# Propagation loop: three-part BF16 split of the chunk results before the transpose-and-sum matmuls, with uneven column chunks and new cross-engine handshakes

A Trainium2 kernel in raw Bass, reviewed for correctness before it was run.

## The reference

~~~python
import numpy as np
import jax
import jax.numpy as jnp
def _softmax(x, axis=-1):
    return jax.nn.softmax(x, axis=axis)
def _gelu(x):
    return jax.nn.gelu(x, approximate=True)
def _silu(x):
    return jax.nn.silu(x)
def _sigmoid(x):
    return jax.nn.sigmoid(x)
def _layernorm(x, axis=-1, eps=1e-05):
    m = jnp.mean(x, axis=axis, keepdims=True)
    v = jnp.var(x, axis=axis, keepdims=True)
    return (x - m) / jnp.sqrt(v + eps)
def _scatter_add(tgt, idx, src, axis=0):
    return tgt.at[idx].add(src)
def _segment_sum(src, seg, n):
    return jax.ops.segment_sum(src, seg, n)
kernel_name = 'mk_gnn_preln_d2_gnn_r32_451b53'
def setup_inputs(seed: int=0):
    np.random.seed(seed)
    _w = jnp.asarray
    def _rec_inputs():
        import jax
        import jax.numpy as jnp
        _gk = jax.random.key(seed)
        x = -0.0005121 + 1.001 * jax.random.normal(jax.random.fold_in(_gk, 1), (3125, 32), jnp.float32)
        src = jax.random.randint(jax.random.fold_in(_gk, 2), (100000,), 0, 3125, jnp.int32)
        dst = jnp.minimum((3125 * jax.random.uniform(jax.random.fold_in(_gk, 3), (100000,)) ** 2.0).astype(jnp.int32), 99999)
        _o = jnp.argsort(dst, stable=True)
        src = src[_o]
        dst = dst[_o]
        edge_attr_4 = 0.000398945 + 1.00003 * jax.random.normal(jax.random.fold_in(_gk, 11), (100000, 4), jnp.float32)
        return (x, src, dst, edge_attr_4)
    x, src, dst, edge_attr_4 = _rec_inputs()
    def _L0_gnn_setup():
        import jax, jax.numpy as jnp
        import numpy as np
        N_NODES = 3125
        N_EDGES = 50000
        IN_DIM = 32
        HID = 64
        OUT_DIM = 32
        EDGE_DIM = 4
        key = jax.random.key(seed)
        ks = jax.random.split(key, 12)
        x = jax.random.normal(ks[0], (N_NODES, IN_DIM), dtype=jnp.float32)
        edge_index = jax.random.randint(ks[1], (2, N_EDGES), 0, N_NODES, dtype=jnp.int32)
        edge_attr = jax.random.normal(ks[2], (N_EDGES, EDGE_DIM), dtype=jnp.float32)
        def lin(k, fan_in, fan_out):
            kw, kb = jax.random.split(k)
            bound = 1.0 / np.sqrt(fan_in)
            W = jax.random.uniform(kw, (fan_in, fan_out), minval=-bound, maxval=bound, dtype=jnp.float32)
            b = jax.random.uniform(kb, (fan_out,), minval=-bound, maxval=bound, dtype=jnp.float32)
            return (W, b)
        W1, b1 = lin(ks[3], 2 * IN_DIM, HID)
        W2, b2 = lin(ks[4], HID, 2 * HID)
        W3, b3 = lin(ks[5], 2 * HID, HID)
        W4, b4 = lin(ks[6], HID, OUT_DIM)
        return {'x': x, 'edge_index': edge_index, 'edge_attr': edge_attr, 'W1': W1, 'b1': b1, 'W2': W2, 'b2': b2, 'W3': W3, 'b3': b3, 'W4': W4, 'b4': b4}
    _L0_gnn_all = _L0_gnn_setup()
    _L0_gnn_in = {k: v for k, v in _L0_gnn_all.items() if k in ('W1', 'b1', 'W2', 'b2', 'W3', 'b3', 'W4', 'b4')}
    del _L0_gnn_all
    def _L1_gnn_setup():
        import jax, jax.numpy as jnp
        import numpy as np
        K = 10
        ALPHA = 0.1
        BETA = 0.9
        N_NODES = 3125
        N_EDGES = 50000
        D_FEAT = 32
        key = jax.random.key(seed)
        k1, k2 = jax.random.split(key)
        x = jax.random.normal(k1, (N_NODES, D_FEAT), dtype=jnp.float32)
        edge_index = jax.random.randint(k2, (2, N_EDGES), 0, N_NODES, dtype=jnp.int64)
        return {'x': x, 'edge_index': edge_index}
    _L1_gnn_all = _L1_gnn_setup()
    _L1_gnn_in = {k: v for k, v in _L1_gnn_all.items() if k in ()}
    del _L1_gnn_all
    return {'x': x, 'src': src, 'dst': dst, 'edge_attr_4': edge_attr_4, 'L0_gnn_W1': _L0_gnn_in['W1'], 'L0_gnn_b1': _L0_gnn_in['b1'], 'L0_gnn_W2': _L0_gnn_in['W2'], 'L0_gnn_b2': _L0_gnn_in['b2'], 'L0_gnn_W3': _L0_gnn_in['W3'], 'L0_gnn_b3': _L0_gnn_in['b3'], 'L0_gnn_W4': _L0_gnn_in['W4'], 'L0_gnn_b4': _L0_gnn_in['b4']}
def reference(x, src, dst, edge_attr_4, L0_gnn_W1, L0_gnn_b1, L0_gnn_W2, L0_gnn_b2, L0_gnn_W3, L0_gnn_b3, L0_gnn_W4, L0_gnn_b4):
    import jax
    import jax.numpy as jnp
    def _L0_gnn_ref(x, edge_index, edge_attr, W1, b1, W2, b2, W3, b3, W4, b4):
        import jax, jax.numpy as jnp
        import numpy as np
        N_NODES = 3125
        N_EDGES = 50000
        IN_DIM = 32
        HID = 64
        OUT_DIM = 32
        EDGE_DIM = 4
        j_idx = edge_index[0]
        i_idx = edge_index[1]
        x_j = x[j_idx]
        x_i = x[i_idx]
        msg = jnp.concatenate([x_i, x_j - x_i], axis=-1)
        h = jax.nn.relu(msg @ W1 + b1)
        h = jax.nn.relu(h @ W2 + b2)
        h = jax.nn.relu(h @ W3 + b3)
        m = h @ W4 + b4
        s = jax.ops.segment_sum(m, i_idx, num_segments=N_NODES)
        cnt = jax.ops.segment_sum(jnp.ones((m.shape[0],), m.dtype), i_idx, num_segments=N_NODES)
        return s / jnp.maximum(cnt, 1.0)[:, None]
    def _L1_gnn_ref(x, edge_index):
        import jax, jax.numpy as jnp
        import numpy as np
        K = 10
        ALPHA = 0.1
        BETA = 0.9
        N_NODES = 3125
        N_EDGES = 50000
        D_FEAT = 32
        n = x.shape[0]
        row, col = (edge_index[0], edge_index[1])
        ones = jnp.ones(row.shape[0], dtype=x.dtype)
        deg = jax.ops.segment_sum(ones, row, num_segments=n)
        deg = jnp.maximum(deg, jnp.asarray(1.0, x.dtype))
        w = jax.lax.rsqrt(deg[row] * deg[col])
        h = x
        out = h
        for _ in range(K):
            msg = w[:, None] * out[col]
            out = jax.ops.segment_sum(msg, row, num_segments=n)
            out = out * BETA + h * ALPHA
        gamma = BETA ** K + ALPHA * sum((BETA ** i for i in range(K)))
        return out / jnp.asarray(gamma, x.dtype)
    edge_index = jnp.stack([src, dst])
    h = jnp.maximum(_layernorm(x, axis=-1), 0.0)
    x = x + _L0_gnn_ref(h, edge_index, edge_attr_4, L0_gnn_W1, L0_gnn_b1, L0_gnn_W2, L0_gnn_b2, L0_gnn_W3, L0_gnn_b3, L0_gnn_W4, L0_gnn_b4)
    h = jnp.maximum(_layernorm(x, axis=-1), 0.0)
    x = x + _L1_gnn_ref(h, edge_index)
    return x
_drawn_inputs = setup_inputs
def setup_inputs(seed=0):
    import zlib
    import numpy as np
    out = dict(_drawn_inputs(seed))
    spreads = {}
    factors = {'L0_gnn_W1': 4.294, 'L0_gnn_b1': 8.0, 'L0_gnn_b2': 4.484}
    for name, (base, spread) in spreads.items():
        noise = np.random.default_rng([zlib.crc32(name.encode()), seed]).standard_normal(out[name].shape)
        drawn = base * np.exp(spread * noise) if base else spread * noise
        out[name] = jnp.asarray(drawn.astype(out[name].dtype))
    for name, factor in factors.items():
        out[name] = (out[name] * factor).astype(out[name].dtype)
    return out
~~~

## The kernel before

This version passed the check below.

Parts that the change does not touch are left out, as marked.

~~~python
import numpy as np
import concourse.bass as bass
from concourse import mybir
from contextlib import ExitStack
F32 = mybir.dt.float32
BF16 = mybir.dt.bfloat16
F16 = mybir.dt.float16
I32 = mybir.dt.int32
I16 = mybir.dt.int16
ALU = mybir.AluOpType
ACT = mybir.ActivationFunctionType
AX = mybir.AxisListType
NODES, EDGES, FEAT, HID, HID2 = 3125, 100000, 32, 64, 128
P = 128
BLOCKS = -(-NODES // P)
LASTN = NODES - (BLOCKS - 1) * P
HI = BLOCKS
TILES = 4
BATCH = TILES * P
BATCHES = -(-EDGES // BATCH)
TAIL = EDGES - (BATCHES - 1) * BATCH
GB = BATCHES - P
SPAN = 64
PSPAN = 20
PWIN, PARTS = 32, 3
PCOLS = PSPAN * HI
SLOTS = 4
PROWS = PARTS * PWIN
PAD_DST = 4095
CCOLS = -(-(NODES + PSPAN) * HI // 2) * 2
SCOLS = BLOCKS * P
ITERS, ALPHA, BETA = 10, 0.1, 0.9
GAMMA = float(np.float32(BETA ** ITERS + ALPHA * sum(BETA ** i for i in range(ITERS))))
EPS = 1e-5
CHUNK = 512
CHUNKS = -(-NODES // CHUNK)
SCANS = 4
SCAN = -(-NODES * BLOCKS // ((ITERS - 2) * SCANS) // 2) * 2
assert SCAN * (ITERS - 2) * SCANS <= CCOLS
def build(nc, x, src, dst, W1, b1, W2, b2, W3, b3, W4, b4, out):
    V, A, T, G = nc.vector, nc.scalar, nc.tensor, nc.gpsimd
    ctx = ExitStack()
    with ctx:
        def sb(name, shape, dt):
            return ctx.enter_context(nc.sbuf_tensor(name, shape, dt))
        def sem(name):
            return ctx.enter_context(nc.semaphore(name))
        def dram(name, shape, dt):
            return nc.dram_tensor(name, shape, dt, kind="Internal").ap()
        TABC = 8
# ... lines 51 to 59 left out
        C = sb("C", [P, CCOLS], BF16)
# ... lines 61 to 106 left out
        r = Region(work[:, :])
        stage = [r.take(P * HI // 2).bitcast(BF16) for _ in range(2)]
        maxima = stage[1][:, 0:SCAN]
        mrow = stage[1].bitcast(F32)[0:1, 1400:1400 + P + 1]
        ycur = stage[0].bitcast(F32)[:, 0:BLOCKS * FEAT].rearrange("p (b f) -> p b f", f=FEAT)
        ygat = stage[0].bitcast(F32)[:, 800:800 + TILES * FEAT]
        ylo = stage[0].bitcast(F32)[:, 1000:1000 + TILES * P].rearrange("p (j n) -> p j n", j=TILES)
        yexp = stage[1].bitcast(F32)[:, 0:HI * FEAT].rearrange("p (a f) -> p a f", f=FEAT)
        zrow = stage[1].bitcast(F32)[0:1, 1088:1600]
        yhi = stage[1].bitcast(F32)[:, 800:800 + TILES * HI].rearrange("p (j n) -> p j n", j=TILES)
        x1 = r.take(BLOCKS * FEAT).rearrange("p (b f) -> p b f", f=FEAT)
        hg = r.take(BLOCKS * FEAT).rearrange("p (b f) -> p b f", f=FEAT)
        ah = r.take(BLOCKS * FEAT).rearrange("p (b f) -> p b f", f=FEAT)
        TMPF = r.at
        osb = [r.take(CHUNK)[0:3 * FEAT] for _ in range(2)]
        r = Region(sT[:, :])
        y3 = [r.take(BLOCKS * 3 * FEAT // 2).bitcast(BF16).rearrange("p (b k f) -> p b k f", k=3, f=FEAT) for _ in range(2)]
        yv = r.take(4 * FEAT).rearrange("p (b f) -> p b f", f=FEAT)
        yr = r.take(4 * FEAT).rearrange("p (b f) -> p b f", f=FEAT)
        sum3 = r.take(FEAT)
        TAILF = SCOLS + 9 * 1024
        T0 = CCOLS - 2 * TAILF
        T1 = CCOLS - 2 * 4 * 2 * BATCH
        r = Region(C[:, T0:T0 + 2 * TAILF].bitcast(F32))
        def batches(dt):
            return r.take(2 * BATCH).bitcast(dt).rearrange("p (c e) -> p c e", c=2)
        hT = r.take(SCOLS)[0:FEAT + 1, :]
        dN, sN, aN = (batches(I32) for _ in range(3))
        relF, keyF, floF, srcf, dclF = (batches(F32) for _ in range(5))
        fhi = srcf
        pqr = batches(F32)
        r = Region(sT[:, :])
        xc, sq, hn, x_sb = (r.take(BLOCKS * FEAT).rearrange("p (b f) -> p b f", f=FEAT) for _ in range(4))
# ... lines 140 to 143 left out
        w1b = r.take(HID)[0:FEAT]
        b3f = r.take(TILES * HID).rearrange("p (j n) -> p j n", j=TILES)[0:96]
        ident = r.take(P)
        relN = r.take(BATCH).bitcast(I16).rearrange("p (c e) -> p c e", c=2)
# ... lines 148 to 154 left out
        psum = ctx.enter_context(nc.psum_tensor("psum", [P, 8, 512], F32))
        banks = [psum[:, n, :] for n in range(8)]
        H1, H2, H3, CP = banks[0:2], banks[2], banks[3], banks[6:8]
        SEG, DEG = psum[:, 4, 0:SPAN], psum[:, 5, 0:HI]
# ... lines 159 to 173 left out
        s_pq1 = sem("s_pq1")
        s_b3, s_b3p = sem("s_b3"), sem("s_b3p")
        ohT_made, ohS_made = sem("ohT_made"), sem("ohS_made")
        ohC_made = [sem(f"ohC_made{u}") for u in range(2)]
        cp_done = [sem(f"cp_done{u}") for u in range(2)]
        cp_added = [sem(f"cp_added{u}") for u in range(2)]
        h1_done, h1_out = sem("h1_done"), sem("h1_out")
        h2_done, h2_out, h3_done, h3_out = sem("h2_done"), sem("h2_out"), sem("h3_done"), sem("h3_out")
        seg_done, seg_added = sem("seg_done"), sem("seg_added")
        s_gen, flag_set, turns, edges_done = sem("s_gen"), sem("flag_set"), sem("turns"), sem("edges_done")
        scanned, s_max, s_max2, flag2_set, turns2 = sem("scanned"), sem("s_max"), sem("s_max2"), sem("flag2_set"), sem("turns2")
        s_x1pad, s_x1, s_res, s_out, s_out2 = sem("s_x1pad"), sem("s_x1"), sem("s_res"), sem("s_out"), sem("s_out2")
        staged, turned, turn_a, turn_d = sem("staged"), sem("turned"), sem("turn_a"), sem("turn_d")
        m_done, m_read, ones_set = sem("m_done"), sem("m_read"), sem("ones_set")
        v2, sd2, dmx, sdd = sem("v2"), sem("sd2"), sem("dmx"), sem("sdd")
        y_set, o_done, o_out, r_done, y_made = sem("y_set"), sem("o_done"), sem("o_out"), sem("r_done"), sem("y_made")
        y_step, gathers_begun = sem("y_step"), sem("gathers_begun")
        y2_step, landed_gen = sem("y2_step"), sem("landed_gen")
        landed_y = [sem(f"landed_y{k}") for k in range(3)]
        NP, NW, NC = (-(-NODES // n) for n in (PWIN, SPAN, PSPAN))
        LOADS = 3 * 16
        PSTEP, SSTEP, CSTEP = 16 + 3, 4, 4
        P_AT = LOADS + 2
        MLP_AT = P_AT + NP * PSTEP
        S_AT = MLP_AT + 6
        K_AT = S_AT + NW * SSTEP
        C_AT = K_AT + 8
        TURNS = C_AT + NC * CSTEP
        GCOL = 13
        Y_LOADS = 2 * 16
        YT_AT = Y_LOADS + 4
        YTURNS = YT_AT + 2 * TILES
        PASS = 16 + 1 + BATCHES * YTURNS + 1
# ... lines 207 to 213 left out
        SPLIT = [(0, 5), (5, 10), (10, 18), (18, HI)]
        TD = 2 * 5
        psum_b = psum[:, :, :].bitcast(BF16)
        bankb = [b[:, :].bitcast(BF16) for b in banks]
        MB = 15
        def later(i, n):
            return not (isinstance(i, int) and i < n)
        def turned_cols(w, lo, n):
            return C[:, bass.ds(w * NODES + lo, n)]
        FILLS = [("hT", n) for n in range(7)] + [("src", c) for c in range(2)] + [("pq", n) for n in range(7)] + \
                [(a, c) for a in ("rel", "lo", "hi", "key", "dcol") for c in range(2)]
        PQ_DONE = FILLS.index(("pq", 6)) + 1
        SRC_DONE = FILLS.index(("src", 1)) + 1
        PRE = len(FILLS)
        NAT = {"src": srcf, "lo": floF, "hi": fhi, "key": keyF, "rel": relF, "dcol": dclF}
        def groups(n):
            return range(4 * n, min(4 * n + 4, BLOCKS))
        def part(n, k):
            return pq[:, :, 4 * n:4 * n + len(groups(n)), k, :]
        def by_half(buf, k):
# ... lines 234 to 236 left out
        def _(sp):
            xv = x[0:(BLOCKS - 1) * P, :].rearrange("(b p) f -> p b f", p=P)
            sp.dma_start(x_sb[:, 0:BLOCKS - 1, :], xv).then_inc(s_x, 16)
            sp.wait_ge(s_pads, 3)
            sp.dma_start(x_sb[0:LASTN, BLOCKS - 1, :], x[(BLOCKS - 1) * P:NODES, :]).then_inc(s_x, 16)
            full = (BATCHES - 1 - P)
            for nat, e in ((dN, dst), (sN, src)):
# ... lines 244 to 281 left out
            def edges():
# ... lines 283 to 289 left out
                for i in range(BATCHES - SLOTS, BATCHES):
                    load(i, i % 2, (i + 2) % SLOTS if i + 2 < BATCHES else None)
            def edges_general():
                sp.wait_ge(s_gen, 32)
# ... lines 294 to 303 left out
                        sp.wait_ge(turns, at + P_AT + w * PSTEP)
                        sp.dma_start(pw[:, 0, 0, :], p_tab[bass.ds(w * PWIN, PWIN), :].rearrange("r (k f) -> k r f", k=PARTS)).then_inc(turns, 16)
            general(sp, edges, edges_general)
            sp.wait_ge(s_x1pad, 1)
            sp.dma_start(x1[:, 0:BLOCKS - 1, :], xv).then_inc(s_x1, 16)
            sp.dma_start(x1[0:LASTN, BLOCKS - 1, :], x[(BLOCKS - 1) * P:NODES, :]).then_inc(s_x1, 16)
            sp.wait_ge(s_max, 1)
            sp.dma_start(max_d.rearrange("(n o) -> n o", o=1), roff[:, 0:1]).then_inc(s_max2, 16)
            sp.wait_ge(s_max2, 16)
            sp.dma_start(mrow[:, 1:P + 1], max_d.rearrange("(o n) -> o n", o=1)).then_inc(s_max2, 16)
            for n in range(CHUNKS):
                sp.wait_ge(s_res, n + 1)
                lo, hi = 4 * n, min(4 * n + 4, BLOCKS)
                if hi < BLOCKS:
                    sp.dma_start(out[lo * P:hi * P, :].rearrange("(b p) f -> p b f", p=P), ycur[:, lo:hi, :]).then_inc(s_out, 16)
                else:
                    sp.dma_start(out[lo * P:NODES, :], ycur[0:LASTN, lo, :]).then_inc(s_out, 16)
            sp.wait_ge(s_out, 16 * CHUNKS)
            sp.wait_ge(flag2_set, 1)
            large = sp.value_load(flags[0:1, 1:2], min_val=0, max_val=1)
            with sp.If(large > 0):
                with sp.Fori(0, ITERS + 1) as t:
                    sp.wait_ge(turns2, t * PASS + 1)
                    sp.dma_start(y_tab.rearrange("(b p) f -> p b f", p=P), ycur).then_inc(turns2, 16)
                    with sp.Fori(0, BATCHES) as i:
                        at = t * PASS + 17 + i * YTURNS + 1
                        sp.wait_ge(turns2, at)
                        sp.dma_start(gidx[:, 0, :], idx_d[:, bass.ds(TILES * i, TILES)]).then_inc(turns2, 16)
                        sp.wait_ge(turns2, at + 16)
                        sp.dma_start(gidx[:, 1, :], dcol_d[:, bass.ds(TILES * i, TILES)]).then_inc(turns2, 16)
                sp.wait_ge(turns2, (ITERS + 1) * PASS + 1)
                sp.dma_start(out[0:(BLOCKS - 1) * P, :].rearrange("(b p) f -> p b f", p=P), ycur[:, 0:BLOCKS - 1, :]).then_inc(s_out2, 16)
                sp.dma_start(out[(BLOCKS - 1) * P:NODES, :], ycur[0:LASTN, BLOCKS - 1, :]).then_inc(s_out2, 16)
                sp.wait_ge(s_out2, 32)
        @block.gpsimd
        def _(g):
            G.iota(iota_c[:, :], [[1, PCOLS]], base=0, channel_multiplier=0, allow_small_or_imprecise_dtypes=True).then_inc(s_const, 1)
            G.iota(iota_l[:, :], [[1, P]], base=0, channel_multiplier=0, allow_small_or_imprecise_dtypes=True).then_inc(s_const, 1)
            G.iota(iota_s[:, :], [[1, SPAN]], base=0, channel_multiplier=0, allow_small_or_imprecise_dtypes=True).then_inc(s_const, 1)
            G.iota(pcol[:, :], [[1, 1]], base=0, channel_multiplier=1, allow_small_or_imprecise_dtypes=True).then_inc(s_const, 1)
            for k in range(PARTS):
                g.wait_ge(s_const, 4 + k)
                G.iota(pmod[k * PWIN:(k + 1) * PWIN, :], [[1, 1]], base=0, channel_multiplier=1, allow_small_or_imprecise_dtypes=True).then_inc(s_const, 1)
            g.wait_ge(s_const, 7)
            G.memset(ident[:, :], 0.0).then_inc(s_const, 1)
# ... lines 349 to 395 left out
        def _(act):
# ... lines 397 to 404 left out
            for k in range(PARTS):
                act.dma_start(b3f[32 * k:32 * k + 1, :, :], b3.rearrange("(o n) -> o n", o=1).unsqueeze(1).to_broadcast([1, TILES, HID])).then_inc(s_w, 16)
            act.wait_ge(s_var, 1)
            A.activation(stats[:, 2, :], stats[:, 1, :], ACT.Sqrt).then_inc(s_std, 1)
            def second_part(n):
                k = len(groups(n))
                act.wait_ge(s_pqr, n + 1)
                A.activation(part(n, 1), by_half(pqr[:, n % 2, :], k), ACT.Copy).then_inc(s_pq1, 1)
            for f, (what, n) in enumerate(FILLS):
                act.wait_ge(s_fill, f + 1)
                bank = banks[f % 8]
                if what == "hT":
                    w = len(groups(n)) * P
                    A.activation(hT[0:FEAT, n * 512:n * 512 + w], bank[0:FEAT, 0:w], ACT.Copy).then_inc(s_evac, 1)
                elif what == "pq":
                    k = len(groups(n))
                    A.activation(part(n, 0), by_half(bank, k), ACT.Copy).then_inc(s_evac, 1)
                    if n:
                        second_part(n - 1)
                    if n == 6:
                        second_part(n)
                else:
                    dest = {"src": idxt, "lo": locol, "hi": hicol, "key": key, "rel": relcol, "dcol": dcolt}[what]
                    gc = P if n == 0 else GB
                    A.activation(dest[:, n * P:n * P + gc, :].rearrange("p g j -> p j g"),
                                 bank[:, :].rearrange("p (j g) -> p j g", j=TILES)[:, :, 0:gc], ACT.Copy).then_inc(s_evac, 1)
            def stage1(i, s):
                act.wait_ge(h1_done, i + 1)
# ... lines 433 to 445 left out
            def counts_out(i, u):
                act.wait_ge(cp_done[u], i + 1)
                if later(i, 1):
                    act.wait_ge(cp_added[u], i)
                A.activation(cst[:, u, :], CP[u][:, 0:PCOLS], ACT.Copy).then_inc(cst_made[u], 1)
            def step(i, s):
                stage1(i, s)
# ... lines 453 to 473 left out
            act.wait_ge(s_clear0, 1)
            act.wait_ge(s_b3p, 1)
            act.wait_ge(s_gen, 32)
            A.activation(C[:, T1:CCOLS].bitcast(F32), C[:, 0:CCOLS - T1].bitcast(F32), ACT.Copy).then_inc(s_clear, 1)
            general(act, edges, edges_general)
            act.wait_ge(edges_done, 1)
            def turn_out(w, s, k):
                act.wait_ge(turned, w + 1)
                for f in (2, 3):
                    lo, hi = SPLIT[f][0] * P, min(SPLIT[f][1] * P, NODES)
                    ins = A.activation(turned_cols(w, lo, hi - lo)[0:k, :], bankb[4 * s + f][0:k, 0:hi - lo], ACT.Copy)
                ins.then_inc(turn_a, 1)
            act.wait_ge(dmx, 1)
            A.activation(droot, deg, ACT.Sqrt).then_inc(sdd, 1)
            act.wait_ge(v2, 1)
            A.activation(stats[:, 2, :], stats[:, 1, :], ACT.Sqrt).then_inc(sd2, 1)
            with act.Fori(0, BLOCKS // 2) as m:
                for s in range(2):
                    turn_out(2 * m + s, s, P)
            turn_out(BLOCKS - 1, 0, LASTN)
            def chunk_out(t, n, par):
                q = CHUNKS * t + n
                w = min(CHUNK, NODES - n * CHUNK)
                act.wait_ge(o_done, q + 1)
                if not isinstance(t, int) or q >= 2:
                    act.wait_ge(r_done, q - 1)
                A.activation(osb[par][:, 0:w], banks[par][0:3 * FEAT, 0:w], ACT.Copy).then_inc(o_out, 1)
            act.wait_ge(turn_d, BLOCKS)
            for n in range(CHUNKS):
                chunk_out(0, n, n % 2)
            with act.Fori(0, (ITERS - 2) // 2) as m:
                for u in range(2):
                    for n in range(CHUNKS):
                        chunk_out(2 * m + 1 + u, n, (1 + u + n) % 2)
            for n in range(CHUNKS):
                chunk_out(ITERS - 1, n, (ITERS - 1 + n) % 2)
            act.wait_ge(flag2_set, 1)
            large = act.value_load(flags[0:1, 1:2], min_val=0, max_val=1)
            with act.If(large > 0):
# ... lines 513 to 515 left out
        def _(dve):
# ... lines 517 to 521 left out
            def wide(ap):
                return ap.unsqueeze(2).to_broadcast([P, ap.shape[1], FEAT])
            def center(xin, xc, sq):
                link(V.tensor_reduce(stats[:, 0, :], xin, AX.X, ALU.add))
                link(V.tensor_scalar(stats[:, 1, :], stats[:, 0, :], 1.0 / FEAT, None, ALU.mult))
                link(V.tensor_tensor(xc, xin, wide(stats[:, 1, :]), ALU.subtract))
                link(V.tensor_tensor(sq, xc, xc, ALU.mult))
                link(V.tensor_reduce(stats[:, 0, :], sq, AX.X, ALU.add))
# ... lines 530 to 535 left out
            V.memset(w4s[:, FEAT:FEAT + 1], 0.0).then_inc(s_h3one, 1)
            V.memset(b3f, 0.0).then_inc(s_b3, 1)
            V.memset(ones3[:, :], 1.0).then_inc(s_h3one, 1)
            dve.wait_ge(s_h3one, 5)
# ... lines 540 to 543 left out
            dve.wait_ge(s_w, 16 * 12)
            V.tensor_tensor(wpq[0:FEAT, 0:HID], wpq[0:FEAT, 0:HID], w1b[:, :], ALU.subtract).then_inc(s_wpq, 1)
            dve.wait_ge(s_std, 1)
            link(V.reciprocal(stats[:, 3, :], stats[:, 2, :]))
# ... lines 548 to 575 left out
            def third_part(n):
                k = len(groups(n))
                dve.wait_ge(s_pq1, n + 1)
                V.tensor_tensor(part(n, 2), by_half(pqr[:, n % 2, :], k), part(n, 1), ALU.subtract).then_inc(s_pq2, 1)
            for n in range(7):
                k = len(groups(n))
                f = FILLS.index(("pq", n))
                dve.wait_ge(s_evac, f + 1)
                if n >= 2:
                    dve.wait_ge(s_pq2, n - 1)
                V.tensor_tensor(by_half(pqr[:, n % 2, :], k), by_half(banks[f % 8], k), part(n, 0), ALU.subtract).then_inc(s_pqr, 1)
                if n:
                    third_part(n - 1)
            third_part(6)
            dve.wait_ge(s_tab, 16)
            V.tensor_reduce(flags[:, 0:1], tab[:, :].rearrange("o (g c) -> o g c", c=TABC)[:, :, 3], AX.X, ALU.max).then_inc(flag_set, 1)
            for c in range(2):
                link(V.tensor_scalar(relF[:, c, :], dN[:, c, :], bmn[:, c:c + 1], None, ALU.subtract))
            V.memset(stats[:, 0, 0:1], 0.0).then_inc(s_idxN, 1)
            link(V.tensor_scalar(aN, sN, P - 1, None, ALU.bitwise_and))
            V.tensor_copy(floF, aN).then_inc(s_idxN, 1)
            dve.wait_ge(s_idxN, 3)
            link(V.tensor_scalar(aN, sN, 7, None, ALU.arith_shift_right))
            link(V.tensor_copy(fhi, aN))
            link(V.tensor_scalar(keyF, relN, float(HI), None, ALU.mult))
            V.tensor_tensor(keyF, keyF, fhi, ALU.add).then_inc(s_idxN, 1)
            V.tensor_scalar(dclF, dN, float(SCOLS - 1), None, ALU.min).then_inc(s_idxN, 1)
            rest = pqr[0:96, 0, 0:TILES * HID].rearrange("p (j n) -> p j n", j=TILES)
            link(V.tensor_copy(b3p[:, :, :], b3f))
            link(V.tensor_tensor(rest, b3f, b3p[:, :, :], ALU.subtract))
            for k in (1, 2):
                link(V.tensor_copy(b3p[32 * k:32 * k + 32, :, :], rest[32 * k:32 * k + 32]))
            link(V.tensor_tensor(rest[64:96], rest[64:96], b3p[64:96, :, :], ALU.subtract))
            V.tensor_copy(b3p[64:96, :, :], rest[64:96]).then_inc(s_b3p, 1)
            dve.wait_ge(s_evac, PRE)
            dve.wait_ge(s_gen, 32)
            V.memset(C[:, T0 + 2 * SCOLS:T1].bitcast(F32), 0.0).then_inc(s_clear, 1)
            dve.wait_ge(s_tables, 16 * 3)
            dve.wait_ge(s_rel, 32)
            dve.wait_ge(s_dcol, 16)
            V.memset(h3s[:, :, HID:HID + 1], 1.0).then_inc(s_h3one, 1)
            def onehots_p(i, s, loads):
                dve.wait_ge(rel_loaded[s], loads)
                if later(i, 2):
                    dve.wait_ge(h1_done, i - 1)
                V.tensor_scalar(ohT[:, s, :], relb[:, s, :], pmod[0:PROWS, 0:1], None, ALU.is_equal).then_inc(ohT_made, 1)
            def onehots_s(i, s):
                if later(i, 2):
                    dve.wait_ge(seg_done, i - 1)
                V.tensor_tensor(ohS[:, s, :, :], iota_s[:, :].unsqueeze(1).to_broadcast([P, TILES, SPAN]),
                                relcol[:, bass.ds(i, 1), :].rearrange("p o j -> p (o j)").unsqueeze(2).to_broadcast([P, TILES, SPAN]),
                                ALU.is_equal).then_inc(ohS_made, 1)
            def onehots_lo(i, s):
                if later(i, 2):
                    dve.wait_ge(cp_done[1], i - 1)
                V.tensor_tensor(ohL[:, s, :, :], iota_l[:, :].unsqueeze(1).to_broadcast([P, TILES, P]),
# ... lines 632 to 755 left out
            def copy_block(w, s, k):
                if later(w, 2):
                    dve.wait_ge(turned, w - 1)
                V.tensor_copy(stage[s][:, 0:k * HI], C[:, bass.ds(w * (P * HI), k * HI)]).then_inc(staged, 1)
            def turn_out(w, s, k):
                dve.wait_ge(turned, w + 1)
# ... lines 762 to 796 left out
            def split(y, res, dest):
                link(V.tensor_copy(dest[:, :, 0, :], y))
                link(V.tensor_tensor(res, y, dest[:, :, 0, :], ALU.subtract))
                link(V.tensor_copy(dest[:, :, 1, :], res))
                return V.tensor_tensor(dest[:, :, 2, :], res, dest[:, :, 1, :], ALU.subtract)
            for k in range(3):
                q = slice(k * FEAT, (k + 1) * FEAT)
                V.tensor_copy(sum3[q, :], identb[q, q]).then_inc(ones_set, 1)
            split(tmpf, tmpg, y3[0]).then_inc(y_set, 1)
            with dve.Fori(1, BLOCKS // 2 - 1) as m:
                for s in range(2):
                    copy_block(2 * m + 1 + s, 1 - s, P)
                    turn_out(2 * m + s, s, P)
            copy_block(BLOCKS - 2, 1, P)
            turn_out(BLOCKS - 3, 0, P)
            copy_block(BLOCKS - 1, 0, LASTN)
            turn_out(BLOCKS - 2, 1, P)
            turn_out(BLOCKS - 1, 0, LASTN)
            dve.wait_ge(turn_d, BLOCKS)
            dve.wait_ge(turned, BLOCKS)
            V.memset(maxima, 0.0).then_inc(scanned, 1)
            def new_y(t, n, par, src_par, last=False):
                q = CHUNKS * t + n
                lo, hi = 4 * n, min(4 * n + 4, BLOCKS)
                k = hi - lo
                rows = P if hi < BLOCKS else LASTN
                dve.wait_ge(r_done, q + 1)
                if last and n:
                    dve.wait_ge(s_res, n)
                rv = banks[2 + par][0:rows, 0:k * FEAT].rearrange("p (b f) -> p b f", f=FEAT)
                c = (cf if last else c1)[0:rows, lo:hi].unsqueeze(2).to_broadcast([rows, k, FEAT])
                yb, rb = yv[0:rows, 0:k, :], yr[0:rows, 0:k, :]
                done = [0]
                def step(ins):
                    done[0] += 1
                    ins.then_inc(y_step, 1)
                    dve.wait_ge(y_step, (5 * q if not last else 5 * CHUNKS * t + n) + done[0])
                step(V.tensor_tensor(yb, rv, c, ALU.mult))
                if last:
                    V.tensor_tensor(yb, yb, hg[0:rows, lo:hi, :], ALU.add).then_inc(y_made, 1)
                    dve.wait_ge(y_made, q + 1)
                    V.tensor_tensor(ycur[0:rows, lo:hi, :], x1[0:rows, lo:hi, :], yb, ALU.add).then_inc(s_res, 1)
                    return
                step(V.tensor_tensor(yb, yb, ah[0:rows, lo:hi, :], ALU.add))
                dest = y3[1 - src_par][0:rows, lo:hi]
                step(V.tensor_copy(dest[:, :, 0, :], yb))
                step(V.tensor_tensor(rb, yb, dest[:, :, 0, :], ALU.subtract))
                step(V.tensor_copy(dest[:, :, 1, :], rb))
                V.tensor_tensor(dest[:, :, 2, :], rb, dest[:, :, 1, :], ALU.subtract).then_inc(y_made, 1)
            for n in range(CHUNKS):
                new_y(0, n, n % 2, 0)
            with dve.Fori(0, (ITERS - 2) // 2) as m:
# ... lines 849 to 857 left out
            for n in range(CHUNKS):
                new_y(ITERS - 1, n, (ITERS - 1 + n) % 2, (ITERS - 1) % 2, last=True)
                if n == 2:
                    dve.wait_ge(s_max2, 32)
# ... lines 862 to 873 left out
                                    gidx[:, 3, :].unsqueeze(2).to_broadcast([P, TILES, P]), ALU.is_equal).then_inc(turns2, 1)
                    dve.wait_ge(turns2, at + 3)
                    V.tensor_tensor(yhi, iota_l[:, 0:HI].unsqueeze(1).to_broadcast([P, TILES, HI]),
                                    gidx[:, 2, :].unsqueeze(2).to_broadcast([P, TILES, HI]), ALU.is_equal).then_inc(turns2, 1)
                    for j in range(TILES):
                        dve.wait_ge(turns2, at + 4 + 2 * j)
                        V.tensor_tensor(yexp, yhi[:, j, :].unsqueeze(2).to_broadcast([P, HI, FEAT]),
                                        ygat[:, j * FEAT:(j + 1) * FEAT].unsqueeze(1).to_broadcast([P, HI, FEAT]), ALU.mult).then_inc(turns2, 1)
                dve.wait_ge(turns2, (t + 1) * PASS)
            dve.wait_ge(flag2_set, 1)
            large = dve.value_load(flags[0:1, 1:2], min_val=0, max_val=1)
            with dve.If(large > 0):
                dve.wait_ge(s_out, 16 * CHUNKS)
                sums = [psum[:, 0, 0:GCOL * FEAT].rearrange("p (b f) -> p b f", f=FEAT),
                        psum[:, 1, 0:(HI - GCOL) * FEAT].rearrange("p (b f) -> p b f", f=FEAT)]
                parts = [(sums[0], 0, GCOL), (sums[1], GCOL, HI)]
                link(V.memset(zrow, 0.0))
                link(V.memset(ycur, 1.0))
                link(V.memset(ycur[:, BLOCKS - 1, :], 0.0))
                link(V.memset(ycur[0:LASTN, BLOCKS - 1, :], 1.0))
                dve.sem_inc(turns2, 1)
                passes(0, 0, 0)
                for v, lo, hi in parts:
                    link(V.tensor_scalar(deg[:, lo:hi], v[:, :, 0], 1.0, None, ALU.max))
                V.memset(roff[:, :], 0.0).then_inc(dmx, 1)
# ... lines 899 to 902 left out
                link(V.tensor_tensor(ah, hg, wide(dinv), ALU.mult))
                link(V.tensor_scalar(ycur, ah, GAMMA / ALPHA, None, ALU.mult))
                V.tensor_scalar(ah, ah, GAMMA, None, ALU.mult).then_inc(turns2, 1)
                with dve.Fori(0, (ITERS - 1) // 3) as m:
                    for u in (1, 2, 3):
                        t = 3 * m + u
                        passes(t, u % 3, m + u // 3)
                        for v, lo, hi in parts:
                            V.tensor_tensor(ycur[:, lo:hi, :], v, wide(c1[:, lo:hi]), ALU.mult).then_inc(y2_step, 1)
                        dve.wait_ge(y2_step, 2 * t)
                        V.tensor_tensor(ycur, ycur, ah, ALU.add).then_inc(turns2, 1)
                passes(ITERS, ITERS % 3, ITERS // 3)
                for k, (v, lo, hi) in enumerate(parts):
                    link(V.tensor_tensor(ycur[:, lo:hi, :], v, wide(cf[:, lo:hi]), ALU.mult))
                link(V.tensor_tensor(ycur, ycur, hg, ALU.add))
                V.tensor_tensor(ycur, ycur, x1, ALU.add).then_inc(turns2, 1)
        @block.tensor
        def _(pe):
# ... lines 921 to 965 left out
            def stage2(i):
                pe.wait_ge(h1_out, i + 1)
                if later(i, 1):
                    pe.wait_ge(h2_out, i)
                T.matmul(H2, w2s[:, :], h1s, start=True, stop=True).then_inc(h2_done, 1)
            def stage3(i):
                pe.wait_ge(h2_out, i + 1)
# ... lines 973 to 1000 left out
            def edges():
                pe.wait_ge(s_b3p, 1)
                for i in range(SLOTS):
                    step(i, i % 2, i, 32 * (i // 2) + 32, 64)
# ... lines 1005 to 1009 left out
            def edges_general():
                pe.wait_ge(s_b3p, 1)
                with pe.Fori(0, BATCHES) as i:
                    at = i * TURNS + 1
                    pe.wait_ge(turns, at + LOADS)
                    pe.wait_ge(landed_gen, 64 * i + 64)
                    rows_q(H1[0], 0, True).then_inc(turns, 1)
                    with pe.Fori(0, NP) as w:
                        pe.wait_ge(turns, at + P_AT + w * PSTEP + 17)
                        T.matmul(H1[0][0:HID, :], pw[:, 0, 0, :], ohT[:, 0, :], start=False, stop=False, skip_group_check=True).then_inc(turns, 1)
                    pe.wait_ge(turns, at + MLP_AT + 1)
                    T.matmul(H2, w2s[:, :], h1s, start=True, stop=True).then_inc(turns, 1)
                    pe.wait_ge(turns, at + MLP_AT + 3)
                    third_layer().then_inc(turns, 1)
# ... lines 1024 to 1041 left out
            for b in range(BLOCKS):
                bank, k = (banks[6], b) if b < MB else (banks[7], b - MB)
                last = T.matmul(bank[:, k * (FEAT + 1):(k + 1) * (FEAT + 1)], sT[0:HID + 1, b * P:(b + 1) * P], w4s[:, :], start=True, stop=True)
            last.then_inc(m_done, 1)
            def turn(w, s, k):
                pe.wait_ge(staged, w + 1)
                if later(w, 2):
                    pe.wait_ge(turn_a, w - 1)
                    pe.wait_ge(turn_d, w - 1)
                v = stage[s].rearrange("p (t a) -> p t a", a=HI)
                for f, (lo, hi) in enumerate(SPLIT):
                    for a in range(lo, hi):
# ... lines 1054 to 1058 left out
            turn(1, 1, P)
            with pe.Fori(1, BLOCKS // 2) as m:
                for s in range(2):
                    turn(2 * m + s, s, P)
            turn(BLOCKS - 1, 0, LASTN)
            pe.wait_ge(turn_a, BLOCKS)
            pe.wait_ge(turn_d, BLOCKS)
            def gather_groups(t, n, par):
                q = CHUNKS * t + n
                pe.wait_ge(o_out, q + 1)
                if later(t, 1) or q >= 2:
                    pe.wait_ge(y_made, q - 1)
                for b in range(4 * n, min(4 * n + 4, BLOCKS)):
                    k = P if b < BLOCKS - 1 else LASTN
                    o = b - 4 * n
                    last = T.matmul(banks[2 + par][0:k, o * FEAT:(o + 1) * FEAT], osb[par][:, o * P:o * P + k], sum3[0:3 * FEAT, :],
                                    start=True, stop=True)
                last.then_inc(r_done, 1)
            def iteration(t, tp):
                for n in range(CHUNKS):
                    q = CHUNKS * t + n
                    par = (tp + n) % 2
                    w = min(CHUNK, NODES - n * CHUNK)
                    if later(t, 1) or q >= 2:
                        pe.wait_ge(o_out, q - 1)
                    for b in range(BLOCKS):
                        if n == 0 and b % 4 == 0 and later(t, 1):
                            pe.wait_ge(y_made, CHUNKS * (t - 1) + b // 4 + 1)
                        k = P if b < BLOCKS - 1 else LASTN
                        last = T.matmul(banks[par][0:3 * FEAT, 0:w], y3[tp][0:k, b, :, :].rearrange("p k f -> p (k f)"),
                                        C[0:k, b * NODES + n * CHUNK:b * NODES + n * CHUNK + w], start=b == 0, stop=b == BLOCKS - 1)
                        if b == 8 and (n > 0 or later(t, 1)):
                            if n > 0:
                                gather_groups(t, n - 1, 1 - par)
                            else:
                                gather_groups(t - 1, CHUNKS - 1, 1 - par)
                    last.then_inc(o_done, 1)
            pe.wait_ge(y_set, 1)
            pe.wait_ge(ones_set, 3)
            iteration(0, 0)
            with pe.Fori(0, (ITERS - 2) // 2) as m:
                iteration(2 * m + 1, 1)
                iteration(2 * m + 2, 0)
            iteration(ITERS - 1, (ITERS - 1) % 2)
            gather_groups(ITERS - 1, CHUNKS - 1, (ITERS + CHUNKS) % 2)
            pe.wait_ge(flag2_set, 1)
            large = pe.value_load(flags[0:1, 1:2], min_val=0, max_val=1)
            with pe.If(large > 0):
                with pe.Fori(0, ITERS + 1) as t:
                    pe.wait_ge(turns2, t * PASS + 1 + 16)
                    for k in range(2):
                        last = T.matmul(banks[k][:, :], ones1[:, :], zrow[0:1, :], start=True, stop=False, skip_group_check=True)
                    last.then_inc(turns2, 1)
                    with pe.Fori(0, BATCHES) as i:
                        at = t * PASS + 17 + i * YTURNS + 1 + YT_AT
                        for j in range(TILES):
                            pe.wait_ge(turns2, at + 2 * j + 1)
                            for k, (lo, hi) in enumerate(((0, GCOL), (GCOL, HI))):
                                last = T.matmul(banks[k][:, 0:(hi - lo) * FEAT], ylo[:, j, :], yexp[:, lo:hi, :].rearrange("p a f -> p (a f)"),
                                                start=False, stop=False, skip_group_check=True)
                            last.then_inc(turns2, 1)
_INS = ["x", "src", "dst"] + [f"L0_gnn_{a}{n}" for n in range(1, 5) for a in "Wb"]
def kernel(**inputs):
# ... lines 1122 to 1125 left out
    for name in _INS:
        a = np.ascontiguousarray(inputs[name])
        arrays[f"in_{name}"] = a
        args.append(nc.dram_tensor(f"in_{name}", a.shape, mybir.dt.from_np(a.dtype), kind="ExternalInput").ap())
    result = nc.dram_tensor("out_0", (NODES, FEAT), F32, kind="ExternalOutput").ap()
# ... lines 1131 to 1133 left out
~~~

## The change

The ten propagation steps compute a 96-row FP32 product per column chunk, then transpose it and add its three 32-row parts on the tensor engine. The change replaces the FP32 transpose operand with three BF16 parts (high, middle, low). ScalarE and VectorE make these in turn, and three accumulating BF16 matmuls against a BF16 stacked identity recombine them. Chunks become 4, 4, 4, 4, 3, 3 and 3 blocks instead of six of 4 and a stub, and each gather moves to a later point in the next chunk so that the split has time to finish.

~~~diff
--- before.py
+++ after.py
@@ -31,10 +31,13 @@
 SCOLS = BLOCKS * P
 ITERS, ALPHA, BETA = 10, 0.1, 0.9
 GAMMA = float(np.float32(BETA ** ITERS + ALPHA * sum(BETA ** i for i in range(ITERS))))
 EPS = 1e-5
-CHUNK = 512
-CHUNKS = -(-NODES // CHUNK)
+FIRST = [0, 4, 8, 12, 16, 19, 22, BLOCKS]
+CHUNKS = len(FIRST) - 1
+GATHER_AT = [10, 14, 14, 14, 14 + 4, 18, 18]
+def columns(n):
+    return FIRST[n] * P, min(FIRST[n + 1] * P, NODES) - FIRST[n] * P
 SCANS = 4
 SCAN = -(-NODES * BLOCKS // ((ITERS - 2) * SCANS) // 2) * 2
 assert SCAN * (ITERS - 2) * SCANS <= CCOLS
 def build(nc, x, src, dst, W1, b1, W2, b2, W3, b3, W4, b4, out):
@@ -117,14 +120,15 @@
         x1 = r.take(BLOCKS * FEAT).rearrange("p (b f) -> p b f", f=FEAT)
         hg = r.take(BLOCKS * FEAT).rearrange("p (b f) -> p b f", f=FEAT)
         ah = r.take(BLOCKS * FEAT).rearrange("p (b f) -> p b f", f=FEAT)
         TMPF = r.at
-        osb = [r.take(CHUNK)[0:3 * FEAT] for _ in range(2)]
+        osb = [r.take(3 * 512 // 2).bitcast(BF16).rearrange("p (k n) -> p k n", k=3)[0:3 * FEAT] for _ in range(2)]
+        rest = stage[0].bitcast(F32)[0:3 * FEAT, 800:800 + 512]
         r = Region(sT[:, :])
         y3 = [r.take(BLOCKS * 3 * FEAT // 2).bitcast(BF16).rearrange("p (b k f) -> p b k f", k=3, f=FEAT) for _ in range(2)]
         yv = r.take(4 * FEAT).rearrange("p (b f) -> p b f", f=FEAT)
         yr = r.take(4 * FEAT).rearrange("p (b f) -> p b f", f=FEAT)
-        sum3 = r.take(FEAT)
+        sum3 = r.take(FEAT // 2).bitcast(BF16)
         TAILF = SCOLS + 9 * 1024
         T0 = CCOLS - 2 * TAILF
         T1 = CCOLS - 2 * 4 * 2 * BATCH
         r = Region(C[:, T0:T0 + 2 * TAILF].bitcast(F32))
@@ -185,8 +189,9 @@
         s_x1pad, s_x1, s_res, s_out, s_out2 = sem("s_x1pad"), sem("s_x1"), sem("s_res"), sem("s_out"), sem("s_out2")
         staged, turned, turn_a, turn_d = sem("staged"), sem("turned"), sem("turn_a"), sem("turn_d")
         m_done, m_read, ones_set = sem("m_done"), sem("m_read"), sem("ones_set")
         v2, sd2, dmx, sdd = sem("v2"), sem("sd2"), sem("dmx"), sem("sdd")
+        o_hi, o_rest, o_mid = sem("o_hi"), sem("o_rest"), sem("o_mid")
         y_set, o_done, o_out, r_done, y_made = sem("y_set"), sem("o_done"), sem("o_out"), sem("r_done"), sem("y_made")
         y_step, gathers_begun = sem("y_step"), sem("gathers_begun")
         y2_step, landed_gen = sem("y2_step"), sem("landed_gen")
         landed_y = [sem(f"landed_y{k}") for k in range(3)]
@@ -312,14 +317,12 @@
             sp.wait_ge(s_max2, 16)
             sp.dma_start(mrow[:, 1:P + 1], max_d.rearrange("(o n) -> o n", o=1)).then_inc(s_max2, 16)
             for n in range(CHUNKS):
                 sp.wait_ge(s_res, n + 1)
-                lo, hi = 4 * n, min(4 * n + 4, BLOCKS)
-                if hi < BLOCKS:
-                    sp.dma_start(out[lo * P:hi * P, :].rearrange("(b p) f -> p b f", p=P), ycur[:, lo:hi, :]).then_inc(s_out, 16)
-                else:
-                    sp.dma_start(out[lo * P:NODES, :], ycur[0:LASTN, lo, :]).then_inc(s_out, 16)
-            sp.wait_ge(s_out, 16 * CHUNKS)
+                lo, hi = FIRST[n], min(FIRST[n + 1], BLOCKS - 1)
+                sp.dma_start(out[lo * P:hi * P, :].rearrange("(b p) f -> p b f", p=P), ycur[:, lo:hi, :]).then_inc(s_out, 16)
+            sp.dma_start(out[(BLOCKS - 1) * P:NODES, :], ycur[0:LASTN, BLOCKS - 1, :]).then_inc(s_out, 16)
+            sp.wait_ge(s_out, 16 * (CHUNKS + 1))
             sp.wait_ge(flag2_set, 1)
             large = sp.value_load(flags[0:1, 1:2], min_val=0, max_val=1)
             with sp.If(large > 0):
                 with sp.Fori(0, ITERS + 1) as t:
@@ -492,13 +495,15 @@
                     turn_out(2 * m + s, s, P)
             turn_out(BLOCKS - 1, 0, LASTN)
             def chunk_out(t, n, par):
                 q = CHUNKS * t + n
-                w = min(CHUNK, NODES - n * CHUNK)
+                w = columns(n)[1]
                 act.wait_ge(o_done, q + 1)
-                if not isinstance(t, int) or q >= 2:
+                if later(t, 1) or q >= 2:
                     act.wait_ge(r_done, q - 1)
-                A.activation(osb[par][:, 0:w], banks[par][0:3 * FEAT, 0:w], ACT.Copy).then_inc(o_out, 1)
+                A.activation(osb[par][:, 0, 0:w], banks[par][0:3 * FEAT, 0:w], ACT.Copy).then_inc(o_hi, 1)
+                act.wait_ge(o_rest, q + 1)
+                A.activation(osb[par][:, 1, 0:w], rest[:, 0:w], ACT.Copy).then_inc(o_mid, 1)
             act.wait_ge(turn_d, BLOCKS)
             for n in range(CHUNKS):
                 chunk_out(0, n, n % 2)
             with act.Fori(0, (ITERS - 2) // 2) as m:
@@ -599,15 +604,15 @@
             link(V.tensor_copy(fhi, aN))
             link(V.tensor_scalar(keyF, relN, float(HI), None, ALU.mult))
             V.tensor_tensor(keyF, keyF, fhi, ALU.add).then_inc(s_idxN, 1)
             V.tensor_scalar(dclF, dN, float(SCOLS - 1), None, ALU.min).then_inc(s_idxN, 1)
-            rest = pqr[0:96, 0, 0:TILES * HID].rearrange("p (j n) -> p j n", j=TILES)
+            b3rest = pqr[0:96, 0, 0:TILES * HID].rearrange("p (j n) -> p j n", j=TILES)
             link(V.tensor_copy(b3p[:, :, :], b3f))
-            link(V.tensor_tensor(rest, b3f, b3p[:, :, :], ALU.subtract))
+            link(V.tensor_tensor(b3rest, b3f, b3p[:, :, :], ALU.subtract))
             for k in (1, 2):
-                link(V.tensor_copy(b3p[32 * k:32 * k + 32, :, :], rest[32 * k:32 * k + 32]))
-            link(V.tensor_tensor(rest[64:96], rest[64:96], b3p[64:96, :, :], ALU.subtract))
-            V.tensor_copy(b3p[64:96, :, :], rest[64:96]).then_inc(s_b3p, 1)
+                link(V.tensor_copy(b3p[32 * k:32 * k + 32, :, :], b3rest[32 * k:32 * k + 32]))
+            link(V.tensor_tensor(b3rest[64:96], b3rest[64:96], b3p[64:96, :, :], ALU.subtract))
+            V.tensor_copy(b3p[64:96, :, :], b3rest[64:96]).then_inc(s_b3p, 1)
             dve.wait_ge(s_evac, PRE)
             dve.wait_ge(s_gen, 32)
             V.memset(C[:, T0 + 2 * SCOLS:T1].bitcast(F32), 0.0).then_inc(s_clear, 1)
             dve.wait_ge(s_tables, 16 * 3)
@@ -814,13 +819,24 @@
             turn_out(BLOCKS - 1, 0, LASTN)
             dve.wait_ge(turn_d, BLOCKS)
             dve.wait_ge(turned, BLOCKS)
             V.memset(maxima, 0.0).then_inc(scanned, 1)
+            def chunk_out(t, n, par):
+                q = CHUNKS * t + n
+                w = columns(n)[1]
+                dve.wait_ge(o_hi, q + 1)
+                if later(t, 1) or q >= 1:
+                    dve.wait_ge(o_mid, q)
+                    dve.wait_ge(o_out, q)
+                V.tensor_tensor(rest[:, 0:w], banks[par][0:3 * FEAT, 0:w], osb[par][:, 0, 0:w], ALU.subtract).then_inc(o_rest, 1)
+                dve.wait_ge(o_mid, q + 1)
+                V.tensor_tensor(osb[par][:, 2, 0:w], rest[:, 0:w], osb[par][:, 1, 0:w], ALU.subtract).then_inc(o_out, 1)
             def new_y(t, n, par, src_par, last=False):
+                chunk_out(t, n, par)
                 q = CHUNKS * t + n
-                lo, hi = 4 * n, min(4 * n + 4, BLOCKS)
+                lo, hi = FIRST[n], FIRST[n + 1]
                 k = hi - lo
-                rows = P if hi < BLOCKS else LASTN
+                rows = P
                 dve.wait_ge(r_done, q + 1)
                 if last and n:
                     dve.wait_ge(s_res, n)
                 rv = banks[2 + par][0:rows, 0:k * FEAT].rearrange("p (b f) -> p b f", f=FEAT)
@@ -882,9 +898,9 @@
                 dve.wait_ge(turns2, (t + 1) * PASS)
             dve.wait_ge(flag2_set, 1)
             large = dve.value_load(flags[0:1, 1:2], min_val=0, max_val=1)
             with dve.If(large > 0):
-                dve.wait_ge(s_out, 16 * CHUNKS)
+                dve.wait_ge(s_out, 16 * (CHUNKS + 1))
                 sums = [psum[:, 0, 0:GCOL * FEAT].rearrange("p (b f) -> p b f", f=FEAT),
                         psum[:, 1, 0:(HI - GCOL) * FEAT].rearrange("p (b f) -> p b f", f=FEAT)]
                 parts = [(sums[0], 0, GCOL), (sums[1], GCOL, HI)]
                 link(V.memset(zrow, 0.0))
@@ -1067,28 +1083,29 @@
                 q = CHUNKS * t + n
                 pe.wait_ge(o_out, q + 1)
                 if later(t, 1) or q >= 2:
                     pe.wait_ge(y_made, q - 1)
-                for b in range(4 * n, min(4 * n + 4, BLOCKS)):
+                for b in range(FIRST[n], FIRST[n + 1]):
                     k = P if b < BLOCKS - 1 else LASTN
-                    o = b - 4 * n
-                    last = T.matmul(banks[2 + par][0:k, o * FEAT:(o + 1) * FEAT], osb[par][:, o * P:o * P + k], sum3[0:3 * FEAT, :],
-                                    start=True, stop=True)
+                    o = b - FIRST[n]
+                    for part in range(3):
+                        last = T.matmul(banks[2 + par][0:k, o * FEAT:(o + 1) * FEAT], osb[par][:, part, o * P:o * P + k], sum3[0:3 * FEAT, :],
+                                        start=part == 0, stop=part == 2)
                 last.then_inc(r_done, 1)
             def iteration(t, tp):
                 for n in range(CHUNKS):
                     q = CHUNKS * t + n
                     par = (tp + n) % 2
-                    w = min(CHUNK, NODES - n * CHUNK)
+                    at, w = columns(n)
                     if later(t, 1) or q >= 2:
-                        pe.wait_ge(o_out, q - 1)
+                        pe.wait_ge(o_rest, q - 1)
                     for b in range(BLOCKS):
-                        if n == 0 and b % 4 == 0 and later(t, 1):
-                            pe.wait_ge(y_made, CHUNKS * (t - 1) + b // 4 + 1)
+                        if n == 0 and b in FIRST and later(t, 1):
+                            pe.wait_ge(y_made, CHUNKS * (t - 1) + FIRST.index(b) + 1)
                         k = P if b < BLOCKS - 1 else LASTN
                         last = T.matmul(banks[par][0:3 * FEAT, 0:w], y3[tp][0:k, b, :, :].rearrange("p k f -> p (k f)"),
-                                        C[0:k, b * NODES + n * CHUNK:b * NODES + n * CHUNK + w], start=b == 0, stop=b == BLOCKS - 1)
-                        if b == 8 and (n > 0 or later(t, 1)):
+                                        C[0:k, b * NODES + at:b * NODES + at + w], start=b == 0, stop=b == BLOCKS - 1)
+                        if b + 1 == GATHER_AT[n] and (n > 0 or later(t, 1)):
                             if n > 0:
                                 gather_groups(t, n - 1, 1 - par)
                             else:
                                 gather_groups(t - 1, CHUNKS - 1, 1 - par)
~~~

## The check

The check is the build for the chip, then a run in the instruction-level simulator with its race detector on. The run must end, and the outputs must be finite and agree with the reference within bounds. The ways it can end:

A. it passes
B. a data race: two accesses to the same memory (SBUF, PSUM or DRAM) that nothing orders, a PSUM bank conflict among them
C. a semaphore race: a wait that different increments can meet, or an increment or clear that is not ordered with a wait and can change what the wait sees
D. deadlock or hang: instructions wait on each other for ever, whether the build finds the cycle, the simulator stops, or the run times out
E. NaN or inf turns up in an output or on the way
F. wrong values: finite, but they differ from the reference by more than the check allows
G. a read of memory that was never written or still holds another tile's data, or an access out of bounds
H. the build refuses the kernel: no space, an operand or instruction that the hardware rules do not allow, or a check of the builder such as low-precision accumulation
I. the chip stops the program with an error

## The review, before the run

**Indices.** `BLOCKS` is 25 and `CHUNKS` stays 7. `columns(n)` gives widths 512 (four times), 384 (twice) and 309, ending at 2816 + 309 = 3125. `par` equals `q % 2` on PE, ACT and DVE, because 7 is odd. The final gather's `(ITERS + CHUNKS) % 2` is 1, the parity of q = 69.

**Chunk banks `banks[par]`.** PE writes them, ACT reads them for the high part, and DVE reads them for `rest`. DVE reads after `dve.wait_ge(o_hi, q + 1)`, and ACT's read follows `o_done`. PE reuses the bank at q after `pe.wait_ge(o_rest, q - 1)`, so DVE's read of chunk q-2 is finished, and ACT's before it through `o_hi`. ACT and DVE never read one bank together.

**`osb[par]`.** ACT writes parts 0 and 1 and DVE writes part 2. `o_out` now comes from DVE after `o_mid` reached q+1, so PE's wait on `o_out` covers all three. ACT overwrites at q after `r_done >= q-1`. DVE waited for the same count in `new_y(q-2)`.

**`rest`.** There is a single copy. Before DVE rewrites it, `o_mid >= q` closes ACT's read and `o_out >= q` closes DVE's own. It sits at FP32 columns 800 to 1312 of `stage[0]`, which has 1600. `ycur` ends at 800, and `maxima` and `mrow` are in `stage[1]`. The last staging read is closed by `dve.wait_ge(turned, BLOCKS)`. The local name that would have shadowed it is now `b3rest`.

**Deadlock.** DVE's `chunk_out(q)` follows `new_y(q-1)`, which needs gather q-1. PE issues that gather inside chunk q, before `o_done` of q. The gather needs only `o_out >= q`, from chunk q-1. At n = 0 the gather of the previous iteration's last chunk comes after block 9, while the wait for its `y_made` is at block 22. The wait at block 19 is for chunk 5, gathered during the previous chunk. Every `GATHER_AT` entry is below 25, so no gather is skipped.

**Counts.** `o_hi`, `o_rest`, `o_mid` and `o_out` each rise by one per chunk, from one engine, to 70. `y_step` still rises five per ordinary chunk and one per last chunk. `s_out` gets 7 + 1 DMAs, and both visible waits say `16 * (CHUNKS + 1)`. The extra store follows the wait for `s_res` 7.

**Last chunk with `rows = P`.** Block 24 has 53 real rows, so DVE now reads rows 53 to 127 of columns 64 to 96 that this gather did not write. The same bank received those cells two chunks earlier (chunk 4 has three full blocks), so they are written and finite. That holds at t = 0 too, where q = 6 follows q = 4 in `banks[2]`. The results land in padding rows of `y3` and `ycur`, and the matmuls (`0:k`) and the store (`0:LASTN`) skip these. `c1`, `ah`, `hg` and `x1` must be finite there; the visible code builds the initial split over all partitions.

**Accumulation.** Three matmuls per block use `start=part == 0, stop=part == 2`, finished before the next block's start. The Trainium skill's PSUM page says a start clears bits across the bank but not data, so completed neighbours survive. The open chunk group is in another bank.

**Operands and numerics.** DVE takes one PSUM input. Mixed FP32/BF16 subtraction was already used for `pqr`. Three BF16 parts carry about 24 bits and the identity products are exact. `sum3` is 32 BF16 columns copied from 32-aligned diagonal blocks.

**Space, the least trusted place.** `osb` grows from 1024 to 1536 words, so `work` is used to 3200 + 2400 + 1536 = 7136. Its size is in omitted lines. `TMPF` is 5600, and two 800-word temporaries from there would reach 7200, which suggests room. If they lie there, their last reads precede `y_set`, which PE awaits before any `o_done`, so ACT's first `osb` write is ordered.

Chances: A 84, B 4, C 1, D 2, E 2, F 2, G 2, H 3, I 0.

Forecast: A

## The result

The version passed the check.

## Which parts matter

Each of these was run through the same check:

- the change without its part at lines 818 to 886 (from `def new_y(t, n, par, src_par, last=False):`) of the kernel before: deadlocked ("DeadlockException: Deadlock detected! / simulate(): machine quiescent with 55 timeline(s) still parked — deadlock: /   core 0 I-1319: parked on SemWait { wait: SyncWait { sync_type: semaphore, id: 183, ant_name: Some("o_rest"), wait_mode: sem_ge_imm, wait_value: Some(1), wait_reg: None }, receive_overhead_ns: 8 }")

## Why

The pass came from the full check, so order, space and values all held for the drawn inputs. One ablation was run; the rest below is argued from the code, and every slip named is not run unless stated.

**The VectorE half of the split.** Per chunk, ScalarE copies the high part (`o_hi`). VectorE then computes `rest` (`o_rest`), ScalarE copies the middle part (`o_mid`), and VectorE computes the low part (`o_out`). VectorE's half is `chunk_out(t, n, par)`, the first statement of `new_y`, ahead of `dve.wait_ge(r_done, q + 1)`.

The run without this part deadlocked with a wait on `o_rest`, value 1. Two waits can carry that value: ScalarE's `act.wait_ge(o_rest, q + 1)` at q = 0, and TensorE's `pe.wait_ge(o_rest, q - 1)` at q = 2. TensorE cannot get that far. During q = 1, after block 13 (`GATHER_AT[1]` is 14), it issues gather 0, which first waits for `o_out` to reach 1. So, by program order, the reported waiter is ScalarE at q = 0; the message does not name the engine.

The only increments of `o_rest` and `o_out` are in the removed VectorE code. With that code gone, VectorE goes straight to its wait on `r_done`, which needs gather 0, which needs `o_out`. Calling `chunk_out` after the `r_done` wait would close the same circle.

**Place of the gather.** At n = 0, TensorE issues the previous iteration's last gather after block 9. Its wait for that chunk's `y_made` comes later, before block 22 (`FIRST.index(22) + 1` is 7). With `GATHER_AT[0]` at 23, the wait would stand before the gather that feeds it and TensorE would block itself.

**Chunk banks.** They now have two readers, ScalarE and then VectorE. TensorE reuses a bank two chunks later only after `pe.wait_ge(o_rest, q - 1)`, which VectorE's read signals and which follows ScalarE's read through `o_hi`. A wait on `o_hi` instead would not itself cover VectorE's read; here that read would still be ordered, because during chunk q-1 TensorE has already waited for `o_out >= q - 1` before gather q-2.

**The single `rest` buffer.** VectorE rewrites it after `dve.wait_ge(o_mid, q)` and `dve.wait_ge(o_out, q)`, which close ScalarE's read and its own. Its columns, 800 to 1312, start where `ycur` ends.

**Accumulation.** The three parts of one block run back to back with `start=part == 0`. The Trainium skill's PSUM page says a start clears the written-bits of the whole bank in the quadrants it touches, but not the data. Finished neighbours therefore keep their sums. With `part` as the outer loop, later starts would clear the bits of earlier blocks, whose next part would overwrite instead of add.

**Last chunk with `rows = P`.** Block 24 has 53 rows, so VectorE reads rows 53 to 127 of columns 64 to 96, which this gather does not write. Chunk 4 wrote those cells two chunks earlier, in the same bank, with three full blocks. The results fall in padding that the matmuls (`0:k`) and the store (`0:LASTN`) leave out.

**Counts.** The output has seven stores in the loop and one for the tail block, and both visible waits ask for `16 * (CHUNKS + 1)`.

**Not settled.** The removed part also held the new block ranges, `rows = P` and one of the `s_out` waits, so the run does not test these separately. Nothing shows whether the branch under `large > 0` was taken. No timing is shown.

## On a chip

The check counts a PSUM bank conflict as a race, and the run reported none. The skill's PSUM page says two engines on one bank and quadrant at once raise an error on trn2, and by the code ScalarE, VectorE and TensorE take turns on each chunk bank through `o_done`, `o_hi` and `o_rest`. No chip run is shown, so neither behaviour there nor any gain in time is established.

## The review in hindsight

The forecast was right. The deciding step was the deadlock paragraph: it placed `chunk_out(q)` after `new_y(q-1)`, said that gather q-1 "needs only `o_out >= q`, from chunk q-1" (it also waits for `y_made` to reach q-2, which comes from the earlier `new_y(q-3)` and closes no circle), and put the n = 0 gather after block 9 against the wait at block 22. The ablation bears out that this handshake carries the loop, since without VectorE's half ScalarE stops at its first wait on `o_rest`.

The count "each rise by one per chunk, from one engine" also mattered, because it rules out a wait met by the wrong increment. The treatment of `rows = P` was thorough: it found which earlier gather wrote the cells, including the first iteration, where no previous one could have done so.

One small gap is that the deadlock paragraph follows VectorE and TensorE but does not walk ScalarE's wait on `r_done` through the same chain. That wait needs gather q-2, which TensorE issues during chunk q-1, before the `o_done` that ScalarE has already awaited, so it cannot close a circle. The place trusted least, the size of `work`, proved sound; its declaration is in omitted lines, so the hedge was fair.

## What to carry to other kernels

When one evacuation copy becomes a chain across two engines, name the single engine that increments each new semaphore, and check that its code comes, on that engine, before any wait that depends on the end of the same chunk's chain; the run without VectorE's half deadlocked with a wait on `o_rest` unmet. Move the semaphore that frees a PSUM bank to the last reader in the chain. When a matmul is split into accumulating parts in a shared bank and quadrant and each region has its own start, finish one region's parts before starting the next, since a start clears the written-bits of the whole bank in its quadrants.
